# Adjacency build: the per-slot signals by which VectorE and GpSimd announce finished one-hot operands to TensorE and to the key loads

A Trainium2 kernel in raw Bass, reviewed for correctness before it was run.

## The reference

~~~python
import numpy as np
import jax
import jax.numpy as jnp
def _softmax(x, axis=-1):
    return jax.nn.softmax(x, axis=axis)
def _gelu(x):
    return jax.nn.gelu(x, approximate=True)
def _silu(x):
    return jax.nn.silu(x)
def _sigmoid(x):
    return jax.nn.sigmoid(x)
def _layernorm(x, axis=-1, eps=1e-05):
    m = jnp.mean(x, axis=axis, keepdims=True)
    v = jnp.var(x, axis=axis, keepdims=True)
    return (x - m) / jnp.sqrt(v + eps)
def _scatter_add(tgt, idx, src, axis=0):
    return tgt.at[idx].add(src)
def _segment_sum(src, seg, n):
    return jax.ops.segment_sum(src, seg, n)
kernel_name = 'mk_gnn_resnorm_d4_gnn_r8_e21d37'
def setup_inputs(seed: int=0):
    np.random.seed(seed)
    _w = jnp.asarray
    def _rec_inputs():
        import jax
        import jax.numpy as jnp
        _gk = jax.random.key(seed)
        x = -0.0001006 + 1 * jax.random.normal(jax.random.fold_in(_gk, 1), (6250, 96), jnp.float32)
        _s = jax.random.randint(jax.random.fold_in(_gk, 2), (100000,), 0, 6250, jnp.int32)
        _d = jax.random.randint(jax.random.fold_in(_gk, 3), (100000,), 0, 6250, jnp.int32)
        _loop = jnp.arange(6250, dtype=jnp.int32)
        src = jnp.concatenate([_s, _d, _loop])
        dst = jnp.concatenate([_d, _s, _loop])
        _o = jnp.argsort(dst, stable=True)
        src = src[_o]
        dst = dst[_o]
        edge_attr_96 = 5.93493e-05 + 1.00006 * jax.random.normal(jax.random.fold_in(_gk, 11), (206250, 96), jnp.float32)
        return (x, src, dst, edge_attr_96)
    x, src, dst, edge_attr_96 = _rec_inputs()
    def _L0_gnn_setup():
        import jax, jax.numpy as jnp
        import numpy as np
        N_NODES = 6250
        N_EDGES = 100000
        IN_DIM = 96
        NUM_HEADS = 8
        HEAD_DIM = IN_DIM // NUM_HEADS
        key = jax.random.key(seed)
        ks = jax.random.split(key, 11)
        s = 1.0 / np.sqrt(IN_DIM)
        return {'x': jax.random.normal(ks[0], (N_NODES, IN_DIM), dtype=jnp.float32), 'edge_index': jax.random.randint(ks[1], (2, N_EDGES), 0, N_NODES, dtype=jnp.int64), 'edge_attr': jax.random.normal(ks[2], (N_EDGES, IN_DIM), dtype=jnp.float32), 'Wq': jax.random.normal(ks[3], (IN_DIM, IN_DIM), dtype=jnp.float32) * s, 'bq': jax.random.normal(ks[4], (IN_DIM,), dtype=jnp.float32) * s, 'Wk': jax.random.normal(ks[5], (IN_DIM, IN_DIM), dtype=jnp.float32) * s, 'bk': jax.random.normal(ks[6], (IN_DIM,), dtype=jnp.float32) * s, 'We': jax.random.normal(ks[7], (IN_DIM, IN_DIM), dtype=jnp.float32) * s, 'be': jax.random.normal(ks[8], (IN_DIM,), dtype=jnp.float32) * s, 'Wv': jax.random.normal(ks[9], (IN_DIM, IN_DIM), dtype=jnp.float32) * s, 'bv': jax.random.normal(ks[10], (IN_DIM,), dtype=jnp.float32) * s}
    _L0_gnn_all = _L0_gnn_setup()
    _L0_gnn_in = {k: v for k, v in _L0_gnn_all.items() if k in ('Wq', 'bq', 'Wk', 'bk', 'We', 'be', 'Wv', 'bv')}
    del _L0_gnn_all
    def _L1_gnn_setup():
        import jax, jax.numpy as jnp
        import numpy as np
        BN_EPS = 1e-05
        key = jax.random.key(seed)
        ks = jax.random.split(key, 5)
        N, E, D = (6250, 100000, 96)
        x = jax.random.normal(ks[0], (N, D), dtype=jnp.float32)
        edge_index = jax.random.randint(ks[1], (2, E), 0, N, dtype=jnp.int64)
        Wl = jax.random.normal(ks[2], (D, D), dtype=jnp.float32) / np.sqrt(D)
        bl = jnp.zeros((D,), dtype=jnp.float32)
        Wr = jax.random.normal(ks[3], (D, D), dtype=jnp.float32) / np.sqrt(D)
        gamma = jnp.ones((D,), dtype=jnp.float32)
        beta = jnp.zeros((D,), dtype=jnp.float32)
        return {'x': x, 'edge_index': edge_index, 'Wl': Wl, 'bl': bl, 'Wr': Wr, 'gamma': gamma, 'beta': beta}
    _L1_gnn_all = _L1_gnn_setup()
    _L1_gnn_in = {k: v for k, v in _L1_gnn_all.items() if k in ('Wl', 'bl', 'Wr', 'gamma', 'beta')}
    del _L1_gnn_all
    def _L2_gnn_setup():
        import jax, jax.numpy as jnp
        import numpy as np
        N = 6250
        E = 100000
        IN = 96
        H = 96
        OUT = 96
        def _gcn(x, W, b, src, dst, norm, n):
            h = x @ W
            msg = h[src] * norm[:, None]
            out = jax.ops.segment_sum(msg, dst, num_segments=n)
            return out + b
        key = jax.random.key(seed)
        ks = jax.random.split(key, 12)
        s = 1.0 / np.sqrt(IN)
        sh = 1.0 / np.sqrt(H)
        return {'x': jax.random.normal(ks[0], (N, IN), dtype=jnp.float32), 'edge_index': jax.random.randint(ks[1], (2, E), 0, N, dtype=jnp.int32), 'W_local': jax.random.uniform(ks[2], (IN, H), jnp.float32, -s, s), 'b_local': jnp.zeros((H,), jnp.float32), 'W_g1': jax.random.uniform(ks[3], (IN, H), jnp.float32, -s, s), 'b_g1': jnp.zeros((H,), jnp.float32), 'W_g2': jax.random.uniform(ks[4], (H, H), jnp.float32, -sh, sh), 'b_g2': jnp.zeros((H,), jnp.float32), 'W_fuse': jax.random.uniform(ks[5], (2 * H, OUT), jnp.float32, -1.0 / np.sqrt(2 * H), 1.0 / np.sqrt(2 * H)), 'b_fuse': jnp.zeros((OUT,), jnp.float32)}
    _L2_gnn_all = _L2_gnn_setup()
    _L2_gnn_in = {k: v for k, v in _L2_gnn_all.items() if k in ('W_local', 'b_local', 'W_g1', 'b_g1', 'W_g2', 'b_g2', 'W_fuse', 'b_fuse')}
    del _L2_gnn_all
    def _L3_gnn_setup():
        import jax, jax.numpy as jnp
        import numpy as np
        N_NODES = 6250
        N_EDGES = 100000
        DIM = 96
        key = jax.random.key(seed)
        k = jax.random.split(key, 6)
        x = jax.random.normal(k[0], (N_NODES, DIM), dtype=jnp.float32)
        edge_index = jax.random.randint(k[1], (2, N_EDGES), 0, N_NODES, dtype=jnp.int64)
        edge_attr = jax.random.normal(k[2], (N_EDGES, DIM), dtype=jnp.float32)
        scale = 1.0 / np.sqrt(DIM)
        W1 = jax.random.normal(k[3], (DIM, DIM), dtype=jnp.float32) * scale
        b1 = jnp.zeros((DIM,), dtype=jnp.float32)
        W2 = jax.random.normal(k[4], (DIM, DIM), dtype=jnp.float32) * scale
        b2 = jnp.zeros((DIM,), dtype=jnp.float32)
        return {'x': x, 'edge_index': edge_index, 'edge_attr': edge_attr, 'W1': W1, 'b1': b1, 'W2': W2, 'b2': b2}
    _L3_gnn_all = _L3_gnn_setup()
    _L3_gnn_in = {k: v for k, v in _L3_gnn_all.items() if k in ('W1', 'b1', 'W2', 'b2')}
    del _L3_gnn_all
    return {'x': x, 'src': src, 'dst': dst, 'edge_attr_96': edge_attr_96, 'L0_gnn_Wq': _L0_gnn_in['Wq'], 'L0_gnn_bq': _L0_gnn_in['bq'], 'L0_gnn_Wk': _L0_gnn_in['Wk'], 'L0_gnn_bk': _L0_gnn_in['bk'], 'L0_gnn_We': _L0_gnn_in['We'], 'L0_gnn_be': _L0_gnn_in['be'], 'L0_gnn_Wv': _L0_gnn_in['Wv'], 'L0_gnn_bv': _L0_gnn_in['bv'], 'L1_gnn_Wl': _L1_gnn_in['Wl'], 'L1_gnn_bl': _L1_gnn_in['bl'], 'L1_gnn_Wr': _L1_gnn_in['Wr'], 'L1_gnn_gamma': _L1_gnn_in['gamma'], 'L1_gnn_beta': _L1_gnn_in['beta'], 'L2_gnn_W_local': _L2_gnn_in['W_local'], 'L2_gnn_b_local': _L2_gnn_in['b_local'], 'L2_gnn_W_g1': _L2_gnn_in['W_g1'], 'L2_gnn_b_g1': _L2_gnn_in['b_g1'], 'L2_gnn_W_g2': _L2_gnn_in['W_g2'], 'L2_gnn_b_g2': _L2_gnn_in['b_g2'], 'L2_gnn_W_fuse': _L2_gnn_in['W_fuse'], 'L2_gnn_b_fuse': _L2_gnn_in['b_fuse'], 'L3_gnn_W1': _L3_gnn_in['W1'], 'L3_gnn_b1': _L3_gnn_in['b1'], 'L3_gnn_W2': _L3_gnn_in['W2'], 'L3_gnn_b2': _L3_gnn_in['b2']}
def reference(x, src, dst, edge_attr_96, L0_gnn_Wq, L0_gnn_bq, L0_gnn_Wk, L0_gnn_bk, L0_gnn_We, L0_gnn_be, L0_gnn_Wv, L0_gnn_bv, L1_gnn_Wl, L1_gnn_bl, L1_gnn_Wr, L1_gnn_gamma, L1_gnn_beta, L2_gnn_W_local, L2_gnn_b_local, L2_gnn_W_g1, L2_gnn_b_g1, L2_gnn_W_g2, L2_gnn_b_g2, L2_gnn_W_fuse, L2_gnn_b_fuse, L3_gnn_W1, L3_gnn_b1, L3_gnn_W2, L3_gnn_b2):
    import jax
    import jax.numpy as jnp
    def _L0_gnn_ref(x, edge_index, edge_attr, Wq, bq, Wk, bk, We, be, Wv, bv):
        import jax, jax.numpy as jnp
        import numpy as np
        N_NODES = 6250
        N_EDGES = 100000
        IN_DIM = 96
        NUM_HEADS = 8
        HEAD_DIM = IN_DIM // NUM_HEADS
        N = x.shape[0]
        H, D = (NUM_HEADS, HEAD_DIM)
        Q_h = (x @ Wq + bq).reshape(N, H, D)
        K_h = (x @ Wk + bk).reshape(N, H, D)
        V_h = (x @ Wv + bv).reshape(N, H, D)
        E = (edge_attr @ We + be).reshape(-1, H, D)
        src_idx = edge_index[0]
        dst_idx = edge_index[1]
        src = K_h[src_idx]
        dest = Q_h[dst_idx]
        score = src * dest / jnp.sqrt(jnp.asarray(D, x.dtype))
        score = score * E
        score = jnp.exp(jnp.clip(score.sum(-1, keepdims=True), -5.0, 5.0))
        msg = V_h[src_idx] * score
        wV = jax.ops.segment_sum(msg, dst_idx, num_segments=N)
        Z = jax.ops.segment_sum(score, dst_idx, num_segments=N)
        h_out = wV / (Z + 1e-06)
        return h_out.reshape(N, H * D)
    def _L1_gnn_ref(x, edge_index, Wl, bl, Wr, gamma, beta):
        import jax, jax.numpy as jnp
        import numpy as np
        BN_EPS = 1e-05
        N = x.shape[0]
        src, dst = (edge_index[0], edge_index[1])
        msg_sum = jax.ops.segment_sum(x[src], dst, num_segments=N)
        deg = jax.ops.segment_sum(jnp.ones_like(src, dtype=x.dtype), dst, num_segments=N)
        neigh_mean = msg_sum / jnp.maximum(deg, 1.0)[:, None]
        h = jnp.einsum('nd,od->no', neigh_mean, Wl) + bl + jnp.einsum('nd,od->no', x, Wr)
        mu = h.mean(axis=0)
        var = h.var(axis=0)
        h = (h - mu) * jax.lax.rsqrt(var + BN_EPS) * gamma + beta
        return jax.nn.relu(h)
    def _L2_gnn_ref(x, edge_index, W_local, b_local, W_g1, b_g1, W_g2, b_g2, W_fuse, b_fuse):
        import jax, jax.numpy as jnp
        import numpy as np
        N = 6250
        E = 100000
        IN = 96
        H = 96
        OUT = 96
        def _gcn(x, W, b, src, dst, norm, n):
            h = x @ W
            msg = h[src] * norm[:, None]
            out = jax.ops.segment_sum(msg, dst, num_segments=n)
            return out + b
        n = x.shape[0]
        loops = jnp.arange(n, dtype=edge_index.dtype)
        src = jnp.concatenate([edge_index[0], loops])
        dst = jnp.concatenate([edge_index[1], loops])
        deg = jax.ops.segment_sum(jnp.ones_like(dst, dtype=x.dtype), dst, num_segments=n)
        dis = jax.lax.rsqrt(jnp.maximum(deg, 1.0))
        norm = dis[src] * dis[dst]
        local = jax.nn.relu(_gcn(x, W_local, b_local, src, dst, norm, n))
        g = jax.nn.relu(_gcn(x, W_g1, b_g1, src, dst, norm, n))
        g = jax.nn.relu(_gcn(g, W_g2, b_g2, src, dst, norm, n))
        combined = jnp.concatenate([local, g], axis=-1)
        return combined @ W_fuse + b_fuse
    def _L3_gnn_ref(x, edge_index, edge_attr, W1, b1, W2, b2):
        import jax, jax.numpy as jnp
        import numpy as np
        N_NODES = 6250
        N_EDGES = 100000
        DIM = 96
        src = edge_index[0]
        dst = edge_index[1]
        msg = jax.nn.relu(x[src] + edge_attr)
        aggr = jax.ops.segment_sum(msg, dst, num_segments=x.shape[0])
        h = x + aggr
        h = jax.nn.relu(h @ W1 + b1) @ W2 + b2
        return x + jax.nn.relu(h)
    edge_index = jnp.stack([src, dst])
    x = _layernorm(x + _L0_gnn_ref(x, edge_index, edge_attr_96, L0_gnn_Wq, L0_gnn_bq, L0_gnn_Wk, L0_gnn_bk, L0_gnn_We, L0_gnn_be, L0_gnn_Wv, L0_gnn_bv), axis=-1)
    x = _layernorm(x + _L1_gnn_ref(x, edge_index, L1_gnn_Wl, L1_gnn_bl, L1_gnn_Wr, L1_gnn_gamma, L1_gnn_beta), axis=-1)
    x = _layernorm(x + _L2_gnn_ref(x, edge_index, L2_gnn_W_local, L2_gnn_b_local, L2_gnn_W_g1, L2_gnn_b_g1, L2_gnn_W_g2, L2_gnn_b_g2, L2_gnn_W_fuse, L2_gnn_b_fuse), axis=-1)
    x = _layernorm(x + _L3_gnn_ref(x, edge_index, edge_attr_96, L3_gnn_W1, L3_gnn_b1, L3_gnn_W2, L3_gnn_b2), axis=-1)
    return x
_drawn_inputs = setup_inputs
def setup_inputs(seed=0):
    import zlib
    import numpy as np
    out = dict(_drawn_inputs(seed))
    spreads = {'L1_gnn_bl': (0.0, 2.0),
     'L1_gnn_gamma': (1.0, 0.2),
     'L1_gnn_beta': (0.0, 0.1),
     'L2_gnn_b_local': (0.0, 0.364),
     'L2_gnn_b_g1': (0.0, 0.582),
     'L2_gnn_b_g2': (0.0, 0.307),
     'L2_gnn_b_fuse': (0.0, 0.1),
     'L3_gnn_b1': (0.0, 0.8),
     'L3_gnn_b2': (0.0, 0.781)}
    factors = {'L0_gnn_bq': 4.475,
     'L0_gnn_bk': 4.646,
     'L0_gnn_be': 3.821,
     'L2_gnn_W_g1': 5.49,
     'L2_gnn_W_g2': 3.213}
    for name, (base, spread) in spreads.items():
        noise = np.random.default_rng([zlib.crc32(name.encode()), seed]).standard_normal(out[name].shape)
        drawn = base * np.exp(spread * noise) if base else spread * noise
        out[name] = jnp.asarray(drawn.astype(out[name].dtype))
    for name, factor in factors.items():
        out[name] = (out[name] * factor).astype(out[name].dtype)
    return out
~~~

## The kernel before

This version passed the check below.

Parts that the change does not touch are left out, as marked.

~~~python
from contextlib import ExitStack
import concourse.bass as bass
from concourse import mybir
ALU = mybir.AluOpType
ACT = mybir.ActivationFunctionType
AX_X = mybir.AxisListType.X
F32 = mybir.dt.float32
I32 = mybir.dt.int32
BF16 = mybir.dt.bfloat16
F16 = mybir.dt.float16
F8 = mybir.dt.float8e4
U8 = mybir.dt.uint8
ds = bass.ds
P = 128
N = 6250
D = 96
E = 206250
H = 8
HD = D // H
COLS = 8
EPB = P * COLS
NB = -(-E // EPB)
NB += NB % 2
PAIRS = NB // 2
FULL = E // EPB
REST = E - FULL * EPB
WIN = 48
ROUNDS = -(-N // WIN)
SUB = COLS // 2
MROWS = D + H + 1
PAIR = 2 * 5
GROUP = PAIR // 2
GCOLS = 2
BANKS = 5
SLOTS = 2 * BANKS
GCAP = P * GCOLS
CHUNK = 50 * PAIR
CHUNKS = -(-N // CHUNK)
assert CHUNKS % 2 == 1 and CHUNKS >= 5
GROUPS = CHUNKS * CHUNK // GROUP
NPAD = max(N + WIN, CHUNKS * CHUNK)
EXACT = 16
TN = 125
TILES = N // TN
ST = 5
STEPS = TILES // ST
HALF = TILES // 2
SN = ST * TN
CUT = 4 * TN
PIECES = ((0, 0, CUT), (CUT, 512, SN - CUT))
GATHERED = 16 * COLS
EPS = 1e-5
CLIP = 5.0 * HD ** 0.5
def semaphores(nc, ctx, names, tag):
    return {n: ctx.enter_context(nc.semaphore(f"{tag}_{n}")) for n in names}
# ... lines 56 to 61 left out
def clear_gather_semaphores(nc, s):
    with nc.Block() as block:
        @block.gpsimd
        def _(pool):
            pool.dma_reset()
            for sem in s.values():
                pool.sem_clear(sem)
def sbuf(nc, name, shape, dt):
    return nc.sbuf_tensor(f"{name}_{nc.next_id()}", shape, dt)
def psum(nc, name, shape, dt):
    return nc.psum_tensor(f"{name}_{nc.next_id()}", shape, dt)
# ... lines 73 to 86 left out
def setup(nc, c, A):
    with ExitStack() as ctx:
        s = semaphores(nc, ctx, ["loaded", "made", "chain", "iota_made", "counted", "bases", "summed", "padded"], "setup")
        iota_i = ctx.enter_context(sbuf(nc, "iota_i", [P, WIN], I32))
        dst_i = ctx.enter_context(sbuf(nc, "dst_i", [P, NB * COLS], I32))
# ... lines 92 to 97 left out
        with nc.Block() as block:
            @block.sync
            def _(sp):
# ... lines 101 to 121 left out
                sp.wait_ge(s["loaded"], 16 * len(loads))
                sp.sem_inc(s["counted"], 1)
                sp.wait_ge(s["padded"], 1)
                sp.dma_start(c.q_table[N:N + WIN, :], zero[:, :]).then_inc(s["loaded"], 16)
                sp.wait_ge(s["loaded"], 16 * len(loads) + 16)
            @block.gpsimd
            def _(pool):
                pool.iota(iota_i[:, :], pattern=[[1, WIN]], base=0, channel_multiplier=0).then_inc(s["iota_made"], 1)
                pool.memset(c.ident[:, :], 0.0).then_inc(s["made"], 1)
                pool.memset(first_row[:, :], 1.0).then_inc(s["made"], 1)
                pool.memset(c.count_row[:, :], 1.0).then_inc(s["made"], 1)
                pool.wait_ge(s["made"], 3)
                pool.affine_select(out=c.ident[:, :], in_=c.ident[:, :], compare_op=ALU.not_equal, fill=1.0,
                                   base=0, pattern=[[-1, P]], channel_multiplier=1).then_inc(s["made"], 1)
                pool.affine_select(out=first_row[:, :], in_=first_row[:, :], compare_op=ALU.is_equal, fill=0.0,
                                   base=0, pattern=[[0, P]], channel_multiplier=1).then_inc(s["made"], 1)
                pool.affine_select(out=c.count_row[:, :], in_=c.count_row[:, :], compare_op=ALU.is_equal, fill=0.0,
                                   base=-(MROWS - 1), pattern=[[0, D]], channel_multiplier=1).then_inc(s["made"], 1)
            @block.vector
            def _(dve):
# ... lines 142 to 149 left out
                ch.then(dve.tensor_copy(c.iota[:, :], iota_i[:, :]))
                dve.wait_ge(s["counted"], 1)
                dve.tensor_copy(c.dst_f[:, :], dst_i[:, :]).then_inc(s["bases"], 1)
                dve.wait_ge(s["summed"], 1)
# ... lines 154 to 161 left out
                dve.wait_ge(s["summed"], 2)
                ch.then(dve.tensor_scalar(c.sorted_[:, :], ps[:, 256:257], float(E), None, ALU.is_equal))
                ch.then(dve.tensor_scalar(count[:, 1:2], c.sorted_[:, :], float(1 - ROUNDS), float(ROUNDS), ALU.mult, ALU.add))
                ch.then(dve.tensor_copy(c.n_rounds[:, :], count[:, 1:2]))
            @block.tensor
            def _(pe):
                pe.wait_ge(s["made"], 6)
                pe.wait_ge(s["bases"], 1)
                pe.matmul(ps[:, 0:NB], first_row[:, :], c.dst_f[:, :].rearrange("p (b g) -> p b g", g=COLS)[:, :, 0],
                          start=True, stop=True).then_inc(s["summed"], 1)
                pe.wait_ge(s["bases"], 2)
                pe.matmul(ps[:, 256:257], ones[:, :], count[:, 0:1], start=True, stop=True).then_inc(s["summed"], 1)
        clear_semaphores(nc, s)
def project(nc, c, A):
    with ExitStack() as ctx:
        s = semaphores(nc, ctx, ["x_loaded", "turned", "turned_copied", "multiplied", "kv_copied", "q_copied", "stored",
                           "ones_made"], "project")
        x_step = ctx.enter_context(sbuf(nc, "x_step", [TN, ST, D], F32))
        xt = ctx.enter_context(sbuf(nc, "xt", [D + 1, SN], F32))
        rows = ctx.enter_context(sbuf(nc, "rows", [TN, ST, 3 * D], F32))
        ps_t = ctx.enter_context(psum(nc, "ps_t", [P, 1024], F32))
        ps_r = ctx.enter_context(psum(nc, "ps_r", [P, ST, 512], F32))
        w = c.w_kvq[:, :, :].rearrange("k a f -> k (a f)")
        with nc.Block() as block:
            @block.sync
            def _(sp):
                def turn(t):
                    wait(sp, s["turned"], t)
                    sp.dma_start(x_step[:, :, :], A["x"].rearrange("(t k p) f -> t p k f", k=ST, p=TN)[ds(t, 1)]
                                 .rearrange("a p k f -> (a p) k f")).then_inc(s["x_loaded"], 16)
                    sp.wait_ge(s["kv_copied"], t + 1)
                    sp.dma_start(c.kv_table.rearrange("(t k p) f -> t p k f", k=ST, p=TN)[ds(t, 1)]
                                 .rearrange("a p k f -> (a p) k f"), rows[:, :, 0:2 * D]).then_inc(s["stored"], 16)
                    sp.wait_ge(s["q_copied"], t + 1)
                    sp.dma_start(c.q_table[0:N, :].rearrange("(t k p) f -> t p k f", k=ST, p=TN)[ds(t, 1)]
                                 .rearrange("a p k f -> (a p) k f"), rows[:, :, 2 * D:]).then_inc(s["stored"], 16)
                steps(sp, turn)
                sp.wait_ge(s["stored"], 32 * STEPS)
            @block.tensor
            def _(pe):
                pe.wait_ge(s["ones_made"], 1)
                def turn(t):
                    pe.wait_ge(s["x_loaded"], t * 16 + 16)
                    for k in range(ST):
                        at = k * TN if k < 4 else 512
                        ins = pe.transpose(ps_t[0:D, at:at + TN], x_step[:, k, :], c.ident[0:TN, 0:TN])
                    ins.then_inc(s["turned"], 1)
                    pe.wait_ge(s["turned_copied"], t + 1)
                    wait(pe, s["kv_copied"], t)
                    wait(pe, s["q_copied"], t)
                    for k in range(ST):
                        ins = pe.matmul(ps_r[0:TN, k, 0:3 * D], xt[:, k * TN:(k + 1) * TN], w, start=True, stop=True)
                    ins.then_inc(s["multiplied"], 1)
                steps(pe, turn)
            @block.scalar
            def _(act):
                def turn(t):
                    act.wait_ge(s["turned"], t + 1)
                    wait(act, s["multiplied"], t)
                    act.activation(xt[0:D, 0:CUT], ps_t[0:D, 0:CUT], ACT.Copy)
                    act.activation(xt[0:D, CUT:SN], ps_t[0:D, 512:512 + TN], ACT.Copy).then_inc(s["turned_copied"], 1)
                    act.wait_ge(s["multiplied"], t + 1)
                    act.wait_ge(s["kv_copied"], t + 1)
                    wait(act, s["stored"], t * 32)
                    act.activation(rows[:, :, 2 * D:], ps_r[0:TN, :, 2 * D:3 * D], ACT.Copy).then_inc(s["q_copied"], 1)
                steps(act, turn)
            @block.vector
            def _(dve):
                dve.memset(xt[D:D + 1, :], 1.0).then_inc(s["ones_made"], 1)
                def turn(t):
                    dve.wait_ge(s["multiplied"], t + 1)
                    wait(dve, s["stored"], t * 32)
                    dve.tensor_copy(rows[:, :, 0:2 * D], ps_r[0:TN, :, 0:2 * D]).then_inc(s["kv_copied"], 1)
                steps(dve, turn)
        clear_semaphores(nc, s)
def edge_keys(nc, c, A):
    with ExitStack() as ctx:
        s = semaphores(nc, ctx, ["loaded", "chain", "made", "stored"], "keys")
        src_i = ctx.enter_context(sbuf(nc, "src_i", [P, NB * COLS], I32))
        src_f = ctx.enter_context(sbuf(nc, "src_f", [P, NB * COLS], F32))
        tile_f = ctx.enter_context(sbuf(nc, "tile_f", [P, NB * COLS], F32))
        tile_i = ctx.enter_context(sbuf(nc, "tile_i", [P, NB * COLS], I32))
        keys = ctx.enter_context(sbuf(nc, "keys", [P, NB * COLS, 2], F32))
        with nc.Block() as block:
            @block.sync
            def _(sp):
                sp.dma_start(src_i[:, :], A["src"].rearrange("b p g -> p b g")).then_inc(s["loaded"], 16)
                sp.wait_ge(s["made"], 1)
                sp.dma_start(c.edge_keys.rearrange("(b p g) a -> p b (g a)", p=P, g=COLS),
                             keys[:, :, :].rearrange("p (b g) a -> p b (g a)", g=COLS)).then_inc(s["stored"], 16)
                sp.wait_ge(s["stored"], 16)
            @block.vector
            def _(dve):
                dve.wait_ge(s["loaded"], 16)
                ch = Chain(dve, s["chain"])
                ch.then(dve.tensor_copy(src_f[:, :], src_i[:, :]))
                ch.then(dve.tensor_scalar(tile_f[:, :], src_f[:, :], -(TN - 1) / 2, 1.0 / TN, ALU.add, ALU.mult))
                ch.then(dve.tensor_copy(tile_i[:, :], tile_f[:, :]))
                ch.then(dve.tensor_copy(tile_f[:, :], tile_i[:, :]))
                dve.scalar_tensor_tensor(out=keys[:, :, 1], in0=tile_f[:, :], scalar=float(-TN), in1=src_f[:, :],
                                         op0=ALU.mult, op1=ALU.add)
                ch.then(dve.scalar_tensor_tensor(out=keys[:, :, 0], in0=c.dst_f[:, :], scalar=float(TILES),
                                                 in1=tile_f[:, :], op0=ALU.mult, op1=ALU.add))
                dve.sem_inc(s["made"], 1)
        clear_semaphores(nc, s)
def group_starts(nc, c):
    with ExitStack() as ctx:
        s = semaphores(nc, ctx, ["moved", "chain"], "starts")
        counts = ctx.enter_context(sbuf(nc, "counts", [1, N], F32))
        ends = ctx.enter_context(sbuf(nc, "ends", [1, N], F32))
        with nc.Block() as block:
            @block.sync
            def _(sp):
                sp.dma_start(counts[:, :], c.sums[MROWS - 1:MROWS, 0:N]).then_inc(s["moved"], 16)
            @block.vector
            def _(dve):
                ch = Chain(dve, s["chain"])
                if GROUPS > N // GROUP:
                    dve.memset(c.starts[:, N // GROUP:], 0)
                ch.then(dve.memset(c.starts[:, 0:1], 0))
                dve.wait_ge(s["moved"], 16)
                ch.then(dve.tensor_tensor_scan(ends[:, :], counts[:, :], counts[:, :], 0.0, ALU.add, ALU.max))
                dve.tensor_copy(c.starts[:, 1:N // GROUP],
                                ends[:, :].rearrange("p (g d) -> p g d", d=GROUP)[:, 0:N // GROUP - 1, GROUP - 1])
        clear_semaphores(nc, s)
def build_adjacency(nc, c):
    names = ["even_loaded", "odd_loaded", "key_made", "row_made", "counted"]
    with ExitStack() as ctx:
        s = semaphores(nc, ctx, [f"{n}{i}" for n in names for i in range(SLOTS)] + [f"copied{i}" for i in range(BANKS)]
                       + ["stored0", "stored1", "begun", "begun_act", "begun_sp", "iota_made", "chain", "reduced", "checked",
                          "converted"], "adjacency")
        even_loaded, odd_loaded, key_made, row_made, counted = ([s[f"{n}{i}"] for i in range(SLOTS)] for n in names)
        copied = [s[f"copied{i}"] for i in range(BANKS)]
        stored = [s["stored0"], s["stored1"]]
        loaded = [even_loaded, odd_loaded]
        def sb(name, shape, dt=F32):
            return ctx.enter_context(sbuf(nc, name, shape, dt))
        wide = max(GROUP * TILES, TN)
        strip = sb("strip", [TN, 2, TILES, CHUNK], F8)
        iota = sb("iota_h", [P, wide], F16)
        first_key = c.rel[:, 0:GROUPS]
        keys = c.base_f[:, 0:2 * SLOTS * GCOLS * 2].rearrange("p (e s j a) -> p e s j a", e=2, s=SLOTS, j=GCOLS)
        by_key = sb("by_key", [P, SLOTS, GCOLS, GROUP * TILES], BF16)
        by_row = sb("by_row", [P, SLOTS, GCOLS, TN], BF16)
        integers = by_key[:, :, :, :].rearrange("p s j k -> p (s j k)").bitcast(I32)
        first_i, iota_i = integers[:, 0:GROUPS], integers[:, GROUPS:GROUPS + wide]
        found = c.y_nodes[:, 0:2, 0:CHUNK // PAIR]
        totals = c.y_nodes[:, 2, 0:4]
        ones = c.y_nodes[:, 2, 4:5]
        ps = ctx.enter_context(psum(nc, "ps_pair", [P, BANKS, 512], F32))
        ps_sum = ctx.enter_context(psum(nc, "ps_total", [P, 512], F32))
        PAIRS_IN = CHUNK // PAIR
        TURNS = PAIRS_IN // BANKS
        with nc.Block() as block:
            @block.sync
            def _(sp):
                def strip_turn(k, parity):
                    with sp.Fori(0, TURNS // 2) as i:
                        for odd in range(2):
                            turn = k * TURNS + 2 * i + odd
                            _, starts = nc.values_load_multi_w_load_instructions(
                                c.starts[0:1, ds(turn * SLOTS, SLOTS)], engines=[mybir.EngineType.SP],
                                min_val=0, max_val=E)
                            for slot, start in enumerate(starts):
                                sp.wait_ge(key_made[slot], turn + 1)
                                sp.wait_ge(row_made[slot], turn + 1)
                                sp.dma_start(keys[:, odd, slot, :, :].rearrange("p j a -> p (j a)"),
                                             c.edge_keys[ds(start, GCAP), :].rearrange("(p j) a -> p (j a)", j=GCOLS))\
                                    .then_inc(loaded[odd][slot], 16)
                    sp.wait_ge(copied[BANKS - 1], (k + 1) * TURNS + 1)
                    sp.sem_inc(s["begun_sp"], 1)
                    sp.dma_start(c.adjacency[ds(k, 1)].rearrange("a h p f -> p (a h) f"),
                                 strip[:, parity, :, :].rearrange("p (h t) d -> p h (t d)", h=2).bitcast(U8))\
                        .then_inc(stored[parity], 16)
                strip_turn(0, 0)
                with sp.Fori(0, (CHUNKS - 1) // 2) as i:
                    strip_turn(2 * i + 1, 1)
                    strip_turn(2 * i + 2, 0)
                sp.wait_ge(stored[0], 16 * ((CHUNKS + 1) // 2))
                sp.wait_ge(stored[1], 16 * (CHUNKS // 2))
            @block.gpsimd
            def _(pool):
                pool.iota(iota_i, pattern=[[1, wide]], base=0, channel_multiplier=0)\
                    .then_inc(s["iota_made"], 1)
                pool.iota(first_i[:, :], pattern=[[-GROUP * TILES // 2, GROUPS]], base=0, channel_multiplier=0)\
                    .then_inc(s["iota_made"], 1)
                for slot in range(SLOTS):
                    pool.sem_inc(row_made[slot], 2)
                pool.wait_ge(s["converted"], 1)
                with pool.Fori(0, GROUPS // SLOTS // 2) as u:
                    for odd in range(2):
                        for slot in range(SLOTS):
                            pool.wait_ge(loaded[odd][slot], u * 16 + 16)
                            pool.wait_ge(counted[slot], 2 * u + odd + 1)
                            pool.sem_inc(s["begun"], 1)
                            pool.tensor_scalar(by_row[:, slot, 1, :], iota[:, 0:TN], keys[:, odd, slot, 1, 1:2], None,
                                               ALU.is_equal).then_inc(row_made[slot], 1)
            @block.vector
            def _(dve):
                ch = Chain(dve, s["chain"])
                dve.memset(ones[:, :], 1.0)
                dve.memset(totals[:, :], 0.0)
                dve.wait_ge(s["iota_made"], 2)
                dve.tensor_copy(iota[:, :], iota_i[:, :])
                ch.then(dve.tensor_scalar(first_key[:, :], first_i[:, :], -2.0, None, ALU.mult))
                dve.sem_inc(s["converted"], 1)
                for slot in range(SLOTS):
                    dve.sem_inc(key_made[slot], 2)
                def strip_turn(k, parity):
                    with dve.Fori(0, TURNS // 2) as i:
                        for odd in range(2):
                            turn = k * TURNS + 2 * i + odd
                            for slot in range(SLOTS):
                                g = turn * SLOTS + slot
                                dve.wait_ge(loaded[odd][slot], (k * (TURNS // 2) + i) * 16 + 16)
                                dve.wait_ge(counted[slot], turn + 1)
                                for j in range(GCOLS):
                                    dve.tensor_scalar(by_key[:, slot, j, :], iota[:, 0:GROUP * TILES],
                                                      first_key[:, ds(g, 1)], keys[:, odd, slot, j, 0:1],
                                                      ALU.add, ALU.is_equal)
                                dve.tensor_scalar(by_row[:, slot, 0, :], iota[:, 0:TN], keys[:, odd, slot, 0, 1:2], None,
                                                  ALU.is_equal).then_inc(key_made[slot], 1)
                    dve.wait_ge(copied[BANKS - 1], (k + 1) * TURNS + 1)
                    for n, op in ((2, ALU.max), (3, ALU.add)):
                        dve.tensor_reduce(totals[:, n:n + 1], found[:, parity, :], AX_X, op)
                    dve.drain().then_inc(s["reduced"], 1)
                    dve.tensor_tensor(totals[:, 0:1], totals[:, 0:1], totals[:, 2:3], ALU.max)
                    dve.tensor_tensor(totals[:, 1:2], totals[:, 1:2], totals[:, 3:4], ALU.add)
                    dve.drain()
                strip_turn(0, 0)
                with dve.Fori(0, (CHUNKS - 1) // 2) as i:
                    strip_turn(2 * i + 1, 1)
                    strip_turn(2 * i + 2, 0)
                dve.tensor_scalar(totals[:, 0:1], totals[:, 0:1], float(EXACT), None, ALU.is_le)
                dve.drain().then_inc(s["checked"], 1)
                dve.wait_ge(s["checked"], 2)
                dve.tensor_scalar(c.dense_f[:, 0:1], ps_sum[0:1, 0:1], float(TN), None, ALU.is_equal)
                dve.tensor_scalar(c.dense_f[:, 1:2], ps_sum[0:1, 1:2], float(E), None, ALU.is_equal)
                dve.drain()
                dve.tensor_tensor(c.dense_f[:, 2:3], c.dense_f[:, 0:1], c.dense_f[:, 1:2], ALU.mult)
                dve.drain()
                dve.tensor_copy(c.dense[:, :], c.dense_f[:, 2:3])
            @block.tensor
            def _(pe):
                for slot in range(SLOTS):
                    pe.sem_inc(counted[slot], 1)
                with pe.Fori(0, GROUPS // SLOTS) as u:
                    for slot in range(SLOTS):
                        pe.wait_ge(key_made[slot], u + 3)
                        pe.wait_ge(row_made[slot], u + 3)
                        if slot % 2 == 0:
                            pe.wait_ge(copied[slot // 2], u + 1)
                        at = (slot % 2) * GROUP * TILES
                        for j in range(GCOLS):
                            ins = pe.matmul(ps[0:TN, slot // 2, at:at + GROUP * TILES], by_row[:, slot, j, :],
                                            by_key[:, slot, j, :], start=(j == 0), stop=(j == GCOLS - 1))
                        ins.then_inc(counted[slot], 1)
                pe.wait_ge(s["checked"], 1)
                pe.matmul(ps_sum[0:1, 0:2], ones[:, :], totals[:, 0:2], start=True, stop=True).then_inc(s["checked"], 1)
            @block.scalar
            def _(act):
                for h in range(BANKS):
                    act.sem_inc(copied[h], 1)
                def strip_turn(k, parity, before):
                    wait(act, stored[parity], before * 16)
                    if not isinstance(k, int) or k > 1:
                        act.wait_ge(s["reduced"], k - 1)
                    for q in range(PAIRS_IN):
                        h = q % BANKS
                        act.wait_ge(counted[2 * h + 1], k * TURNS + q // BANKS + 2)
                        act.sem_inc(s["begun_act"], 1)
                        act.activation(strip[:, parity, :, q * PAIR:(q + 1) * PAIR],
                                       ps[0:TN, h, 0:PAIR * TILES].rearrange("p (d t) -> p t d", t=TILES), ACT.Copy,
                                       saturate=False, accum_out=found[:, parity, q:q + 1]).then_inc(copied[h], 1)
                strip_turn(0, 0, 0)
                strip_turn(1, 1, 0)
                strip_turn(2, 0, 1)
                with act.Fori(1, (CHUNKS - 1) // 2) as i:
                    strip_turn(2 * i + 1, 1, i)
                    strip_turn(2 * i + 2, 0, i + 1)
        clear_semaphores(nc, s)
def split_rows(nc, c, rows, parts):
    with ExitStack() as ctx:
        s = semaphores(nc, ctx, ["high", "left1", "middle", "left2"], "split")
        left = ctx.enter_context(sbuf(nc, "left", [TN, TILES, D], F32))
        cuts = [slice(k, k + TILES // 5) for k in range(0, TILES, TILES // 5)]
        with nc.Block() as block:
            @block.scalar
            def _(act):
                for at in cuts:
                    act.activation(parts[:, at, 0, :], rows[:, at, :], ACT.Copy).then_inc(s["high"], 1)
                for n, at in enumerate(cuts):
                    act.wait_ge(s["left1"], n + 1)
                    act.activation(parts[:, at, 1, :], left[:, at, :], ACT.Copy).then_inc(s["middle"], 1)
                for n, at in enumerate(cuts):
                    act.wait_ge(s["left2"], n + 1)
                    act.activation(parts[:, at, 2, :], left[:, at, :], ACT.Copy)
            @block.vector
            def _(dve):
                for n, at in enumerate(cuts):
                    dve.wait_ge(s["high"], n + 1)
                    dve.tensor_tensor(left[:, at, :], rows[:, at, :], parts[:, at, 0, :], ALU.subtract)\
                        .then_inc(s["left1"], 1)
                for n, at in enumerate(cuts):
                    dve.wait_ge(s["middle"], n + 1)
                    dve.tensor_tensor(left[:, at, :], left[:, at, :], parts[:, at, 1, :], ALU.subtract)\
                        .then_inc(s["left2"], 1)
        clear_semaphores(nc, s)
def dense_pass(nc, c, rows):
    with ExitStack() as ctx:
        parts = ctx.enter_context(sbuf(nc, "parts", [TN, TILES, 3, D], BF16))
        split_rows(nc, c, rows, parts)
        s = semaphores(nc, ctx, ["loaded0", "loaded1", "used0", "used1", "copied0", "copied1",
                                  "begun_sp", "begun_pe"], "dense")
        loaded, used, copied = ([s[n + "0"], s[n + "1"]] for n in ("loaded", "used", "copied"))
        strip = ctx.enter_context(sbuf(nc, "half_strips", [TN, 2, HALF, CHUNK], F8))
        ps = ctx.enter_context(psum(nc, "ps_sums", [P, 2, 512], F32))
        def strips(eng, body):
            body(0)
            with eng.Fori(1, CHUNKS) as k:
                body(k)
        with nc.Block() as block:
            @block.sync
            def _(sp):
                def turn(k):
                    for h in range(2):
                        wait(sp, used[h], k)
                        sp.sem_inc(s["begun_sp"], 1)
                        sp.dma_start(strip[:, h, :, :].rearrange("p t d -> p (t d)").bitcast(U8),
                                     c.adjacency[ds(k, 1), h].rearrange("a p f -> (a p) f")).then_inc(loaded[h], 16)
                strips(sp, turn)
            @block.tensor
            def _(pe):
                def turn(k):
                    for h in range(2):
                        pe.wait_ge(loaded[h], k * 16 + 16)
                        wait(pe, copied[h], k)
                        pe.sem_inc(s["begun_pe"], 1)
                        for t in range(HALF):
                            for part in range(3):
                                ins = pe.matmul(ps[0:D, h, 0:CHUNK], parts[:, h * HALF + t, part, :], strip[:, h, t, :],
                                                start=(t == 0 and part == 0), stop=(t == HALF - 1 and part == 2))
                        ins.then_inc(used[h], 1)
                strips(pe, turn)
            @block.scalar
            def _(act):
                def turn(k):
                    act.wait_ge(used[0], k + 1)
                    act.activation(c.sums[0:D, ds(k * CHUNK, CHUNK)], ps[0:D, 0, 0:CHUNK], ACT.Copy).then_inc(copied[0], 1)
                strips(act, turn)
            @block.vector
            def _(dve):
                def turn(k):
                    at = c.sums[0:D, ds(k * CHUNK, CHUNK)]
                    dve.wait_ge(copied[0], k + 1)
                    dve.wait_ge(used[1], k + 1)
                    dve.tensor_tensor(at, at, ps[0:D, 1, 0:CHUNK], ALU.add).then_inc(copied[1], 1)
                strips(dve, turn)
        clear_semaphores(nc, s)
def place_windows(nc, c):
    with ExitStack() as ctx:
        s = semaphores(nc, ctx, ["chain"], "windows")
        with nc.Block() as block:
            @block.vector
            def _(dve):
                ch = Chain(dve, s["chain"])
                ch.then(dve.tensor_scalar(c.base_f[:, :], c.first_dst[:, :], c.sorted_[:, 0:1], c.round_base[:, 0:1],
                                          ALU.mult, ALU.add))
                dve.tensor_copy(c.base_i[:, :], c.base_f[:, :])
                dve.tensor_tensor(c.rel[:, 0:NB * COLS].rearrange("p (b g) -> p b g", g=COLS),
                                  c.dst_f[:, :].rearrange("p (b g) -> p b g", g=COLS),
                                  c.base_f[:, :].unsqueeze(2).to_broadcast([P, NB, COLS]), ALU.subtract)
                ch.then(dve.tensor_scalar(c.round_base[:, :], c.round_base[:, :], float(WIN), None, ALU.add))
        clear_semaphores(nc, s)
def edge_pass(nc, c, A, kind, table):
# ... lines 537 to 543 left out
    with ExitStack() as outer, ExitStack() as ctx:
# ... lines 545 to 617 left out
        @block.gpsimd
        def _(pool):
            free = msg_made if attend else sum_made if relu else seg_done
            def gathers(i, slot, is_first, is_last):
                pool.wait_ge(idx_loaded[slot], i * 16 + 16)
                wait(pool, free[slot], i)
                pool.sem_inc(s["begun"], 1)
                for g in range(COLS):
                    pool.indirect_dma_start(got[:, slot, g, :], None, table[:, :],
                                            bass.IndirectOffsetOnAxis(ap=idx[:, slot, g:g + 1], axis=0))\
                        .then_inc(gathered[slot], 16)
            pairs(pool, gathers)
        @block.tensor
        def _(pe):
# ... lines 632 to 643 left out
            def products(i, slot, is_first, is_last):
# ... lines 645 to 648 left out
                for j in range(2):
# ... lines 650 to 653 left out
                    wait(pe, s["onehot_copied"], b * 2 + j)
                    pe.sem_inc(s["begun"], 1)
                    for k in range(SUB):
                        ins = pe.transpose(ps_oh[0:WIN, k * P:(k + 1) * P], onehot[:, slot, j * SUB + k, :], c.ident[:, :])
# ... lines 658 to 678 left out
        def _(act):
# ... lines 680 to 684 left out
            def copies(i, slot, is_first, is_last):
                b = 2 * i + slot
                wait(act, s["eq_ready"], b * 2)
                for j in range(2):
                    act.wait_ge(s["attr_turned"], b * 2 + 1 + j)
                    ins = act.activation(attr_t[0:D, j, :], ps_at[0:D, :], ACT.Copy).then_inc(s["attr_copied"], 1)
                    if j == 1:
                        act.sem_inc(turned[slot], 1)
                    act.wait_ge(s["onehot_turned"], b * 2 + 1 + j)
                    act.activation(onehot_t[:, j, :], ps_oh[0:WIN, :], ACT.Copy).then_inc(s["onehot_copied"], 1)
# ... lines 695 to 706 left out
        def _(dve):
            def make_onehot(b, slot):
                rel = c.rel[:, ds(b * COLS, COLS)].unsqueeze(2).to_broadcast([P, COLS, WIN])
                dve.tensor_tensor(onehot[:, slot, :, :], c.iota[:, :].unsqueeze(1).to_broadcast([P, COLS, WIN]),
                                  rel, ALU.is_equal).then_inc(onehot_made[slot], 1)
            def add_sums(b, slot, n):
                base = dve.value_load(c.base_i[0:1, ds(b, 1)], min_val=0, max_val=N - 1)
# ... lines 714 to 717 left out
            def turn(i, slot, is_first, is_last):
                b = 2 * i + slot
                if attend:
                    ch = Chain(dve, s["chain"], b, 5)
                    dve.wait_ge(gathered[slot], i * GATHERED + GATHERED)
                    for j in range(2):
# ... lines 724 to 727 left out
                        ch.then(dve.tensor_tensor(prod[:, of, :], key_edge[:, of, :],
                                                  ps_q[:, j, 0:SUB * D].rearrange("p (k f) -> p k f", f=D), ALU.mult))
                        dve.sem_inc(s["eq_used"], 1)
                    ch.then(dve.tensor_reduce(score[:, :, :], prod[:, :, :].rearrange("p g (h d) -> p g h d", d=HD),
                                              AX_X, ALU.add))
# ... lines 733 to 760 left out
def layer_norm(dve, ch, c, s, t, n, h, out):
    for k in range(ST):
        ins = dve.bn_stats(n.stats[:, k, :], h[:, k, :])
    ch.then(ins)
    dve.sem_inc(s["taken"], 1)
    for k in range(ST):
        ins = dve.bn_aggr(n.moments[:, k, :], n.stats[:, k, :])
# ... lines 768 to 1007 left out
def after_first_convolution(nc, c, table):
    with ExitStack() as ctx:
# ... lines 1010 to 1023 left out
        with nc.Block() as block:
# ... lines 1025 to 1076 left out
            def _(dve):
                def turn(t):
# ... lines 1079 to 1098 left out
                    ch.then(dve.tensor_tensor(yt[:, :], g[:, :], dis[:, :], ALU.mult))
                    dve.sem_inc(s["y_ready"], 1)
                    ch.then(dve.tensor_copy(c.y_t[:, span(t)], yt[:, :]))
                steps(dve, turn)
# ... lines 1103 to 1249 left out
class Chip:
    def __init__(self, nc, ctx):
# ... lines 1252 to 1293 left out
        self.edge_keys = nc.dram_tensor("edge_keys", [NB * EPB, 2], F32).ap()
        self.adjacency = nc.dram_tensor("adjacency", [CHUNKS, 2, TN, HALF * CHUNK], U8).ap()
        self.kv_table = nc.dram_tensor("kv_table", [N, 2 * D], F32).ap()
        self.q_table = nc.dram_tensor("q_table", [N + WIN, D], F32).ap()
        self.tables = [nc.dram_tensor(f"node_table{i}", [N, D], F32).ap() for i in range(4)]
# ... lines 1299 to 1331 left out
ROWS = ("L0_gnn_bk", "L0_gnn_bv", "L0_gnn_bq", "L0_gnn_be", "L2_gnn_b_fuse", "L3_gnn_b2")
COLUMNS = ("L1_gnn_bl", "L1_gnn_gamma", "L1_gnn_beta", "L2_gnn_b_local", "L2_gnn_b_g1", "L2_gnn_b_g2", "L3_gnn_b1")
def kernel(**inputs):
# ... lines 1335 to 1350 left out
    for k in arrays:
        arrays[k] = np.ascontiguousarray(arrays[k])
        aps[k] = nc.dram_tensor(k + "_in", arrays[k].shape, mybir.dt.from_np(arrays[k].dtype), kind="ExternalInput").ap()
    out = nc.dram_tensor("x_out", (N, D), F32, kind="ExternalOutput").ap()
# ... lines 1355 to 1358 left out
~~~

## The change

In `build_adjacency`, VectorE makes the key one-hots and the first row one-hot of a slot, and GpSimd makes the second row one-hot. The change lets both engines count up one semaphore `made[slot]` instead of one each. TensorE and the SP load loop then need a single wait per slot, with thresholds doubled to cover both producers. It saves ten semaphores and one wait per slot in two hot loops.

~~~diff
--- before.py
+++ after.py
@@ -284,14 +284,14 @@
                 dve.tensor_copy(c.starts[:, 1:N // GROUP],
                                 ends[:, :].rearrange("p (g d) -> p g d", d=GROUP)[:, 0:N // GROUP - 1, GROUP - 1])
         clear_semaphores(nc, s)
 def build_adjacency(nc, c):
-    names = ["even_loaded", "odd_loaded", "key_made", "row_made", "counted"]
+    names = ["even_loaded", "odd_loaded", "made", "counted"]
     with ExitStack() as ctx:
         s = semaphores(nc, ctx, [f"{n}{i}" for n in names for i in range(SLOTS)] + [f"copied{i}" for i in range(BANKS)]
                        + ["stored0", "stored1", "begun", "begun_act", "begun_sp", "iota_made", "chain", "reduced", "checked",
                           "converted"], "adjacency")
-        even_loaded, odd_loaded, key_made, row_made, counted = ([s[f"{n}{i}"] for i in range(SLOTS)] for n in names)
+        even_loaded, odd_loaded, made, counted = ([s[f"{n}{i}"] for i in range(SLOTS)] for n in names)
         copied = [s[f"copied{i}"] for i in range(BANKS)]
         stored = [s["stored0"], s["stored1"]]
         loaded = [even_loaded, odd_loaded]
         def sb(name, shape, dt=F32):
@@ -322,10 +322,9 @@
                             _, starts = nc.values_load_multi_w_load_instructions(
                                 c.starts[0:1, ds(turn * SLOTS, SLOTS)], engines=[mybir.EngineType.SP],
                                 min_val=0, max_val=E)
                             for slot, start in enumerate(starts):
-                                sp.wait_ge(key_made[slot], turn + 1)
-                                sp.wait_ge(row_made[slot], turn + 1)
+                                sp.wait_ge(made[slot], 2 * turn + 2)
                                 sp.dma_start(keys[:, odd, slot, :, :].rearrange("p j a -> p (j a)"),
                                              c.edge_keys[ds(start, GCAP), :].rearrange("(p j) a -> p (j a)", j=GCOLS))\
                                     .then_inc(loaded[odd][slot], 16)
                     sp.wait_ge(copied[BANKS - 1], (k + 1) * TURNS + 1)
@@ -345,18 +344,18 @@
                     .then_inc(s["iota_made"], 1)
                 pool.iota(first_i[:, :], pattern=[[-GROUP * TILES // 2, GROUPS]], base=0, channel_multiplier=0)\
                     .then_inc(s["iota_made"], 1)
                 for slot in range(SLOTS):
-                    pool.sem_inc(row_made[slot], 2)
+                    pool.sem_inc(made[slot], 2)
                 pool.wait_ge(s["converted"], 1)
                 with pool.Fori(0, GROUPS // SLOTS // 2) as u:
                     for odd in range(2):
                         for slot in range(SLOTS):
                             pool.wait_ge(loaded[odd][slot], u * 16 + 16)
                             pool.wait_ge(counted[slot], 2 * u + odd + 1)
                             pool.sem_inc(s["begun"], 1)
                             pool.tensor_scalar(by_row[:, slot, 1, :], iota[:, 0:TN], keys[:, odd, slot, 1, 1:2], None,
-                                               ALU.is_equal).then_inc(row_made[slot], 1)
+                                               ALU.is_equal).then_inc(made[slot], 1)
             @block.vector
             def _(dve):
                 ch = Chain(dve, s["chain"])
                 dve.memset(ones[:, :], 1.0)
@@ -365,9 +364,9 @@
                 dve.tensor_copy(iota[:, :], iota_i[:, :])
                 ch.then(dve.tensor_scalar(first_key[:, :], first_i[:, :], -2.0, None, ALU.mult))
                 dve.sem_inc(s["converted"], 1)
                 for slot in range(SLOTS):
-                    dve.sem_inc(key_made[slot], 2)
+                    dve.sem_inc(made[slot], 2)
                 def strip_turn(k, parity):
                     with dve.Fori(0, TURNS // 2) as i:
                         for odd in range(2):
                             turn = k * TURNS + 2 * i + odd
@@ -379,9 +378,9 @@
                                     dve.tensor_scalar(by_key[:, slot, j, :], iota[:, 0:GROUP * TILES],
                                                       first_key[:, ds(g, 1)], keys[:, odd, slot, j, 0:1],
                                                       ALU.add, ALU.is_equal)
                                 dve.tensor_scalar(by_row[:, slot, 0, :], iota[:, 0:TN], keys[:, odd, slot, 0, 1:2], None,
-                                                  ALU.is_equal).then_inc(key_made[slot], 1)
+                                                  ALU.is_equal).then_inc(made[slot], 1)
                     dve.wait_ge(copied[BANKS - 1], (k + 1) * TURNS + 1)
                     for n, op in ((2, ALU.max), (3, ALU.add)):
                         dve.tensor_reduce(totals[:, n:n + 1], found[:, parity, :], AX_X, op)
                     dve.drain().then_inc(s["reduced"], 1)
@@ -406,10 +405,9 @@
                 for slot in range(SLOTS):
                     pe.sem_inc(counted[slot], 1)
                 with pe.Fori(0, GROUPS // SLOTS) as u:
                     for slot in range(SLOTS):
-                        pe.wait_ge(key_made[slot], u + 3)
-                        pe.wait_ge(row_made[slot], u + 3)
+                        pe.wait_ge(made[slot], 2 * u + 6)
                         if slot % 2 == 0:
                             pe.wait_ge(copied[slot // 2], u + 1)
                         at = (slot % 2) * GROUP * TILES
                         for j in range(GCOLS):
~~~

## The check

The check is the build for the chip, then a run in the instruction-level simulator with its race detector on. The run must end, and the outputs must be finite and agree with the reference within bounds. The ways it can end:

A. it passes
B. a data race: two accesses to the same memory (SBUF, PSUM or DRAM) that nothing orders, a PSUM bank conflict among them
C. a semaphore race: a wait that different increments can meet, or an increment or clear that is not ordered with a wait and can change what the wait sees
D. deadlock or hang: instructions wait on each other for ever, whether the build finds the cycle, the simulator stops, or the run times out
E. NaN or inf turns up in an output or on the way
F. wrong values: finite, but they differ from the reference by more than the check allows
G. a read of memory that was never written or still holds another tile's data, or an access out of bounds
H. the build refuses the kernel: no space, an operand or instruction that the hardware rules do not allow, or a check of the builder such as low-precision accumulation
I. the chip stops the program with an error

## The review, before the run

**Counts.** `GROUPS` is 1300 and `SLOTS` is 10, so there are 130 turns. Each engine primes `made[slot]` with 2, and then adds 1 per turn. The final value is 4 + 260 = 264. TensorE's last threshold is 2·129 + 6 = 264, and SP's last is 2·129 + 2 = 260. Nothing starves, and the old cycle of dependencies is unchanged, so a hang is unlikely.

**TensorE, turn u.** `pe.wait_ge(made[slot], 2 * u + 6)` needs the priming plus both increments of turns 0..u. One producer cannot stand in for the other by running ahead. Turn u+1 on either engine waits for `counted[slot]` at u+2, which TensorE raises only after its turn-u matmuls. The sum is therefore exact, and `by_key` and `by_row` are complete when read. The same `counted` wait protects both from being overwritten early.

**SP, turn t ≥ 2.** `sp.wait_ge(made[slot], 2 * turn + 2)` equals 4 + 2(t−1), both producers through turn t−2. Those are the last readers of `keys[:, odd, slot]`. The increments of turn t−1 may arrive around this wait, but each follows TensorE's turn t−2 and so follows both increments of turn t−2. The double buffer is safe.

**SP, turn 1.** The threshold is 4. One engine alone can reach only 3, its priming plus its turn 0, because its turn 1 needs TensorE's turn 0. Both primings are therefore needed. GpSimd's turn-0 increment can still land before VectorE's priming increment, since `converted` is raised before VectorE's `sem_inc` loop.

**SP, turn 0: the place that deserves the least trust.** The threshold is 2. `pool.sem_inc(made[slot], 2)` meets it alone, and so does `dve.sem_inc(made[slot], 2)`. Nothing orders the two. VectorE waits on `iota_made`, but those increments belong to the iota instructions that precede GpSimd's `sem_inc`, so they do not show that the `sem_inc` has run. `converted` goes the other way and holds back only GpSimd's later loop. The wait therefore has two possible releasers, and which one releases it depends on timing. Before the change, SP waited for 1 on each of two semaphores with one incrementing engine each, so each release was determined.

This ambiguity does not harm the data. The first load writes `keys`, a view of `c.base_f`, and neither engine's preamble touches it. The iotas sit in `by_key`, `first_key` is in `c.rel`, and `totals`, `ones` and `found` are in `c.y_nodes`. A detector that checks semaphore use as well as memory would still object. The rest of the shown kernel gives each waited-on semaphore one producing engine (`kv_copied`/`q_copied`, `copied0`/`copied1`), or orders the producers as `checked` does. `begun` in the edge pass is raised by two engines, but no wait on it is shown.

**Checked and found safe.**
- The four entries of `names` match the four unpacked lists, and no use of `key_made` or `row_made` remains.
- The new waits use loop expressions of the same kind as existing ones.
- `loaded[odd][slot]` keeps one DMA in flight per semaphore.
- PSUM banks are still guarded by `copied[slot // 2]` and `counted`, both unchanged.
- No operand, dtype, shape or arithmetic changes, so values, NaN and build rules are as before.

**Chances.** A 0.20, B 0.03, C 0.73, D 0.02, E 0.00, F 0.01, G 0.00, H 0.01, I 0.00.

Forecast: C

## The result

The version failed with a semaphore race.

~~~text
SemaphoreRace: DVE (I-3211) increments semaphore 174:adjacency_made0 from 2 to 4 and is not ordered after SP (I-11198)'s wait for it >= 2, which can be met by Pool (I-3094) (incremented it to 2) and also by this update: on hardware the wait may pass after either.
~~~

## The repair

A later version passed the same check. Against the failing version:

~~~diff
--- before.py
+++ after.py
@@ -338,20 +338,18 @@
                     strip_turn(2 * i + 2, 0)
                 sp.wait_ge(stored[0], 16 * ((CHUNKS + 1) // 2))
                 sp.wait_ge(stored[1], 16 * (CHUNKS // 2))
             @block.gpsimd
             def _(pool):
                 pool.iota(iota_i, pattern=[[1, wide]], base=0, channel_multiplier=0)\
                     .then_inc(s["iota_made"], 1)
                 pool.iota(first_i[:, :], pattern=[[-GROUP * TILES // 2, GROUPS]], base=0, channel_multiplier=0)\
                     .then_inc(s["iota_made"], 1)
-                for slot in range(SLOTS):
-                    pool.sem_inc(made[slot], 2)
                 pool.wait_ge(s["converted"], 1)
                 with pool.Fori(0, GROUPS // SLOTS // 2) as u:
                     for odd in range(2):
                         for slot in range(SLOTS):
                             pool.wait_ge(loaded[odd][slot], u * 16 + 16)
                             pool.wait_ge(counted[slot], 2 * u + odd + 1)
                             pool.sem_inc(s["begun"], 1)
                             pool.tensor_scalar(by_row[:, slot, 1, :], iota[:, 0:TN], keys[:, odd, slot, 1, 1:2], None,
                                                ALU.is_equal).then_inc(made[slot], 1)
@@ -359,19 +357,19 @@
             def _(dve):
                 ch = Chain(dve, s["chain"])
                 dve.memset(ones[:, :], 1.0)
                 dve.memset(totals[:, :], 0.0)
                 dve.wait_ge(s["iota_made"], 2)
                 dve.tensor_copy(iota[:, :], iota_i[:, :])
                 ch.then(dve.tensor_scalar(first_key[:, :], first_i[:, :], -2.0, None, ALU.mult))
                 dve.sem_inc(s["converted"], 1)
                 for slot in range(SLOTS):
-                    dve.sem_inc(made[slot], 2)
+                    dve.sem_inc(made[slot], 4)
                 def strip_turn(k, parity):
                     with dve.Fori(0, TURNS // 2) as i:
                         for odd in range(2):
                             turn = k * TURNS + 2 * i + odd
                             for slot in range(SLOTS):
                                 g = turn * SLOTS + slot
                                 dve.wait_ge(loaded[odd][slot], (k * (TURNS // 2) + i) * 16 + 16)
                                 dve.wait_ge(counted[slot], turn + 1)
                                 for j in range(GCOLS):
~~~

## Which parts matter

Each of these was run through the same check:

- only the part of the repair at lines 347 to 348 (from `for slot in range(SLOTS):`) of the failing version: deadlocked ("DeadlockException: Deadlock detected! / simulate(): machine quiescent with 5 timeline(s) still parked — deadlock: /   core 0 I-11188: parked on SemWait { wait: SyncWait { sync_type: semaphore, id: 174, ant_name: Some("adjacency_made0"), wait_mode: sem_ge_reg, wait_value: None, wait_reg: Some("SP_tmp_2149") }, receive_overhead_ns: 0 }")
- only the part of the repair at lines 368 to 368 (from `dve.sem_inc(made[slot], 2)`) of the failing version: failed with a semaphore race, as before

## Why

**The fault.** Two unordered increments of `made[slot]` can each meet SP's first wait alone. GpSimd runs `pool.sem_inc(made[slot], 2)` and VectorE runs `dve.sem_inc(made[slot], 2)`. SP waits with `sp.wait_ge(made[slot], 2 * turn + 2)`, which is 2 only when `turn` is 0.

Nothing orders the two primings. VectorE's `dve.wait_ge(s["iota_made"], 2)` is met by the two iotas, which come before GpSimd's priming loop. GpSimd's `pool.wait_ge(s["converted"], 1)` comes after that loop. SP's first load also gives VectorE nothing to wait for before it primes.

The message shows one such order. Pool (I-3094) takes `adjacency_made0` to 2, which is enough for SP (I-11198). DVE (I-3211) then goes "from 2 to 4" and "is not ordered after" that wait. If VectorE had come first, its increment would have released SP.

**How the merge made it.** Before the change SP waited for 1 on each of two semaphores, so both primings were needed. A sum of 2 stands for "at least 1 from each" only if neither engine can give more than 1 by then. Each gave 2.

**The repair.** It deletes GpSimd's priming and makes VectorE's `dve.sem_inc(made[slot], 4)`. The total stays 4, so no threshold moves. SP's first wait now has one possible releaser. Each engine's turn-0 increment follows `loaded[0][slot]`, which SP's load raises only after that wait. SP's turn-1 wait for 4 is already met by the same priming. From SP's turn 2 (6) and TensorE's turn 0 (6) on, a wait cannot be met until both engines' increments have arrived through turn t−2 (SP's turn t) or turn u (TensorE's turn u), because neither engine's next increment can come before both of those.

This cures the ambiguity rather than hiding it. Two engines still raise `made[slot]` each turn and the version passes, so sharing the semaphore was not itself the fault.

**Both hunks are needed.**

Deleting only the GpSimd priming deadlocked. The total priming is then 2, and turn 0 brings `made[0]` to 4.
- In TensorE's code, the turn-0 wait for 6 stands before the matmuls that raise `counted[0]` to 2.
- In VectorE's and GpSimd's code, the turn-1 wait for `counted[0]` at 2 stands before their next increments of `made[0]`.

TensorE therefore waits for VectorE and GpSimd, and both wait for TensorE. SP passes turn 1 at 4, and by this count stops at turn 2, which needs 6. The tool does name SP parked on `adjacency_made0`, with the threshold held in a register.

Raising only VectorE's priming to 4 raced as before, since GpSimd's 2 still meets SP's first wait. That version would also be unsound by count: the primings sum to 6, which meets TensorE's turn-0 wait with no operand made. The run is reported only as a semaphore race, so this second harm is not shown.

**Not settled.** In the failing version SP's turn-1 wait for 4 can also be completed by more than one increment: VectorE's priming, or GpSimd's if it runs late. The message names only the wait for 2, so it is not shown whether the checker would report the other too.

## On a chip

By the code shown, probably only the checker objects. Whichever priming releases SP, the first load writes `keys`, which neither engine's preamble touches, and from turn 2 on the loads, like all of TensorE's waits, still need both engines' increments for the turn whose buffer they reuse or read; the turn-1 load writes the other, unread half of `keys`. The release time could vary on a chip, as the message says, but nothing shown measures a wrong result there.

## The review in hindsight

The forecast was right. The deciding step was to evaluate the doubled threshold at turn 0 and set it against each priming alone: "`pool.sem_inc(made[slot], 2)` meets it alone, and so does `dve.sem_inc(made[slot], 2)`." It then checked both signals that might have ordered the two, `iota_made` and `converted`, and showed which side of the priming loop each falls on. The message names the same three parties.

One supporting argument was weaker than it looked. The review noted that the rest of the shown kernel gives each waited-on semaphore one producing engine or orders its producers. The repaired version passes with two engines still raising `made[slot]` unordered within a turn, so the number of producers does not decide. The runs fit a different test, whether the threshold can be reached while an increment it stands for is still missing, and the review's own counts for TensorE and for SP's later turns already applied that test.

## What to carry to other kernels

When two semaphores are merged and their thresholds added, test each wait against the most that one producer can have contributed by then, start-up primings included. A sum does the work of two separate waits only if it cannot be reached while an increment it stands for is still missing. Check the first trips separately: here the steady-state waits could not be met with one engine's increment missing, and the ambiguity reported was at start-up. When a priming moves to one engine, keep the total, since half the total deadlocked here.
